# A change to a kernel

A Trainium2 kernel in raw Bass. Each change is traced through the code before it is run; then its result is given, and at the end why.

## The inputs

From the reference program:

~~~python
kernel_name = 'mk_xattn_ffn_d2_seqx_r8_3f48c3'
~~~

The reference program's inputs, by name, type and shape:

~~~text
x: float32 [16, 64, 512]
ctx_4096: float32 [16, 64, 512]
L0_ffn_U1: float32 [512, 128]
L0_ffn_V1: float32 [128, 2752]
L0_ffn_U2: float32 [1376, 128]
L0_ffn_V2: float32 [128, 512]
L0_ffn_b1: float32 [2752]
L0_ffn_b2: float32 [512]
L1_xattn_Wq: float32 [1536, 512]
L1_xattn_Wk: float32 [384, 512]
L1_xattn_Wv: float32 [384, 512]
L1_xattn_Wo: float32 [512, 1536]
L1_ffn_gate_w: float32 [16, 512]
L1_ffn_bias: float32 [16]
L1_ffn_Wg: float32 [16, 256, 512]
L1_ffn_Wu: float32 [16, 256, 512]
L1_ffn_Wd: float32 [16, 512, 256]
L1_ffn_Sg: float32 [256, 512]
L1_ffn_Su: float32 [256, 512]
L1_ffn_Sd: float32 [512, 256]
~~~

## The kernel

This version passes the check below. Parts that the changes do not touch are left out, as marked.

~~~python
from contextlib import ExitStack
import concourse.bass as bass
from concourse import mybir
F32 = mybir.dt.float32
I32 = mybir.dt.int32
U32 = mybir.dt.uint32
ALU = mybir.AluOpType
ACT = mybir.ActivationFunctionType
AX_X = mybir.AxisListType.X
P = 128
QD = 32
B, S, D = 16, 64, 512
T = B * S
J = T // P
KC = D // P
DH = 8
RANK, INTER = 128, 1376
NF = -(-INTER // P)
LASTF = INTER - (NF - 1) * P
G, HG, HD = 4, 4, 96
NQT = G * 3
E, I, TOPK = 16, 256, 4
EW = (KC + I // P) * D
COLS = (48, 48, 48, 48, E, E)
COL0 = (0, 48, 96, 144, 192, 208)
TW = 224
TILES = T * TOPK // P + E - 1
RING = 4
PIECES = EW // D
EARLY = 4
EPS = 1e-5
SCALE = float(HD) ** -0.5
def build(nc, x_d, ctx_d, ctxT_d, cst_d, u1_d, v1_d, u2_d, v2_d, b1_d, b2_d,
          wq_d, wk_d, wv_d, wo_d, gw_d, gb_d, we_d, ws_d, free_d, out_d):
    slot_d = nc.dram_tensor("slot_rows", ((P + 1) * P, D), F32, kind="Internal").ap()
    quads_d = slot_d.rearrange("(c a j) (b e) -> c b j a e", a=4, j=QD, b=4)
    id_d = nc.dram_tensor("slots", (P, 2 * P), F32, kind="Internal").ap()
    with ExitStack() as stack:
        def sb(name, shape, dt=F32):
            return stack.enter_context(nc.sbuf_tensor(name, shape, dt))
        def sem(name):
            return stack.enter_context(nc.semaphore(name))
# ... lines 43 to 45 left out
        r1 = sb("r1", [P, 8192])
        r3 = sb("r3", [P, 6144])
        r4 = sb("r4", [P, 3072])
        rq = sb("rq", [P, 8192])
        kv = sb("kv", [P, 14336])
        zrow = sb("zrow", [P, 2, D])
        ident, blk8, tri, ones = (cst[:, i * P:(i + 1) * P] for i in range(4))
# ... lines 53 to 59 left out
        part = cst[:, c0 + 144:c0 + 145]
        landed = cst[:, c0 + 153:c0 + 154]
        part4 = cst[:, c0 + 154:c0 + 155]
        ctxT = r1[:, 0:4096].rearrange("p (k t) -> p k t", k=KC)
        crow = r1[:, 4096:8192].rearrange("p (j d) -> p j d", j=J)
        wq = r1[:, 0:6144].rearrange("p (k m) -> p k m", k=KC)
        prob = r1[:, 6144:7168].rearrange("p (n u s) -> p n u s", n=2, u=4)
        probT = r1[:, 7168:8192].rearrange("p (n c) -> p n c", n=2)
        u1 = r3[:, 0:512].rearrange("p (k r) -> p k r", k=KC)
        v1 = r3[:, 512:512 + 2 * INTER]
        u2 = r3[:, 3264:3264 + NF * RANK].rearrange("p (c r) -> p c r", c=NF)
        v2 = r3[:, 4672:5184]
        b2 = r3[:, 5184:5696]
        b1 = r3[:, 5696:5696 + 2 * NF]
        wo = r3[:, 0:6144].rearrange("p (m d) -> p m d", m=NQT)
        ek = r4[:, 0:1024].rearrange("p (n d) -> p n d", n=2)
        eq = r4[:, 1024:2048].rearrange("p (n d) -> p n d", n=2)
        ekT = r4[:, 2048:3072].rearrange("p (n c) -> p n c", n=2)
        oT = r4[:, 0:3072].rearrange("p (n m t) -> p n m t", n=2, m=NQT)
        qT = rq[:, :].rearrange("p (n b h s) -> p n b h s", n=2, b=4, h=G * HG)
        hs = rq[:, 0:1024].rearrange("p (n t) -> p n t", n=2)
        ha = rq[:, 1024:2048].rearrange("p (n t) -> p n t", n=2)
        pT = rq[:, 2048:2560]
        oz = rq[:, 2560:3072]
        srec = rq[:, 3072:3584]
        sout = rq[:, 3584:4096]
        wk = rq[:, 4096:4096 + KC * G * HD].rearrange("p (k m) -> p k m", k=KC)
        wv = rq[:, 5632:5632 + KC * G * HD].rearrange("p (k m) -> p k m", k=KC)
        kT = kv[:, 0:8192].rearrange("p (g b s) -> p g b s", g=G, b=B)
        v = kv[:, 8192:14336].rearrange("p (b c) -> p b c", b=B)
        ering = kv[:, 0:RING * EW]
        wsh = r1[:, 0:EW]
        zs = r1[:, 3072:3072 + J * I].rearrange("p (j i) -> p j i", j=J)
        graw = kv[:, 8192:8192 + EARLY * D].rearrange("p (j d) -> p j d", j=EARLY)
        xrow = rq[:, 0:1024].rearrange("p (n d) -> p n d", n=2)
        xT = rq[:, 1024:2048].rearrange("p (n c) -> p n c", n=2)
# ... lines 96 to 140 left out
        wts = sb("wts", [P, P + 1])
        sidx = sb("sidx", [P, 2], I32)
        blank = rq[:, 7168:8192]
        ps = stack.enter_context(nc.psum_tensor("ps", [P, 8, 512], F32))
        nE = tb[:, 0, :]
        s_cst = sem("identity_and_blocks_loaded")
        s_tables = sem("count_constants_loaded")
        s_c = [sem(f"context_rows_loaded{j}") for j in range(J)]
        s_x = [sem(f"x_rows_loaded{j}") for j in range(J)]
        s_wk = sem("wk_loaded")
        s_wv = sem("wv_loaded")
        s_ct = [sem(f"ctxT_loaded{h}") for h in range(J // 2)]
        s_ffw = sem("ffn_weights_loaded")
        s_small = sem("gate_weights_loaded")
        s_wq = sem("wq_loaded")
        s_wo = sem("wo_loaded")
        s_ws = sem("shared_weights_loaded")
        s_ms = sem("memsets_done")
        s_idz = sem("slots_freed")
        s_pad = sem("free_rows_zeroed")
        chain_v = sem("vector_chain")
        chain_p = sem("pool_chain")
        s_stat = sem("stats_done")
        s_rstd = sem("rstd_done")
        s_ncm = sem("ctx_negmax_done")
        s_nmr = sem("x_shift_done")
        s_ek = sem("exp_k_done")
        s_eq = sem("exp_q_done")
        s_tr = sem("transposes_done")
        s_trc = sem("transposes_copied")
        s_kvs = sem("kvs_done")
# ... lines 172 to 176 left out
        s_xb = sem("x1_plus_b2_done")
        s_pr = sem("kv_projection_done")
        s_prc = sem("kv_projection_copied")
        s_pt = sem("rank_in_done")
        s_ptc = sem("rank_in_copied")
# ... lines 182 to 188 left out
        s_q = sem("q_done")
# ... lines 190 to 234 left out
        s_out = sem("output_started")
        ctx_units = []
        for h in range(2):
            ctx_units += [("v", j, 0) for j in range(4 * h, 4 * h + 4)]
            ctx_units += [("k", t, h, 0) for t in range(3)]
        lat_units = []
        for h in range(2):
            lat_units.append([("k", t, h, 1) for t in range(3)] + [("v", j, 1) for j in range(4 * h, 4 * h + 4)])
        prog = []
        fill = list(ctx_units)
        def unit():
            return ("kv", fill.pop(0))
        prog += [("a_stat", 0), ("a_stat", 1), ("a_prep", 0), ("a_t", 0), ("a_q", 0), ("a_prep", 1), unit(), ("a_stat", 2),
                 ("a_kvs", 0), ("a_t", 1), ("a_prep", 2), ("a_q", 1), unit(), ("a_stat", 3)]
        for j in range(J):
            prog += [("a_out", j), ("x1", j)]
            if j + 1 < J:
                prog.append(("a_kvs", j + 1))
            if j + 2 < J:
                prog += [("a_t", j + 2), ("a_q", j + 2)]
            prog.append(unit())
            if j >= 2:
                prog.append(("ln_z", 1, j - 2))
            if j >= 1:
                prog.append(("ln_stat", 1, j - 1))
            if j + 4 < J:
                prog.append(("a_stat", j + 4))
            if j + 3 < J:
                prog.append(("a_prep", j + 3))
            if j >= 3:
                prog.append(("ln_t", 1, j - 3))
            if j in (1, 3, 5, 6):
                prog.append(unit())
        prog += [("f_in", 0), ("ln_t", 1, J - 3)]
        for h in range(2):
            beside = {0: [(1, 6), (1, 7)], 1: [(2, j) for j in range(4)]}[h]
            for c in range(NF):
                prog.append(("f_gu", h, c))
                if h == 1 and c < 2:
                    prog += [("f_out", j) for j in ((1, 2), (3,))[c]]
                if c:
                    prog.append(("f_z", h, c - 1))
                i = c // 2
                if c % 2 == 0 and i < len(beside):
                    if beside[i] != (1, 6):
                        prog.append(("ln_stat", *beside[i]))
                if c % 2 == 1 and i < len(beside):
                    prog.append(("ln_z", *beside[i]))
                if c % 2 == 0 and 1 <= i <= len(beside):
                    prog.append(("ln_t", *beside[i - 1]))
            prog += [("f_z", h, NF - 1), ("f_oz", h)]
            if h == 0:
                prog.append(("f_in", 1))
            for j in (range(1), range(4, 8))[h]:
                prog.append(("f_out", j))
        for i, u in enumerate(lat_units[0]):
            if i < 4:
                prog.append(("ln_stat", 2, 4 + i))
            prog.append(("kv", u))
            if i < 4:
                prog.append(("ln_z", 2, 4 + i))
            if 1 <= i < 5:
                prog.append(("ln_t", 2, 3 + i))
        for i, u in enumerate(lat_units[1]):
            prog.append(("kv", u))
            if i in (1, 3, 5, 6):
                prog.append(("q", 0, (1, 3, 5, 6).index(i)))
        NU = 2 * B
        tail_of = ((10, 1, "ln_z"), (11, 2, "ln_t"), (12, 1, "gate"), (13, 1, "place"))
        WAY = [((7, 0, "op0"), (9, 0, "op1"), (9, 1, "ln_stat")) + tail_of,
               ((7, 0, "op0"), (8, 0, "op1"), (9, 1, "ln_stat")) + tail_of,
               ((6, 0, "op0"), (7, 0, "op1"), (7, 1, "ln_stat"), (8, 1, "ln_z"), (9, 2, "ln_t"), (9, 1, "gate"),
                (10, 1, "place"))]
        def way(n, place):
            here = [(what, 3, j) if what[:3] == "ln_" else (what, j)
                    for j in range(J) for off, at, what in WAY[(j >= 4) + (j >= 5)] if at == place and n == 4 * j + off]
            prog.extend(sorted(here, key=lambda step: step[0] != "ln_z"))
        BESIDE = {25: (0,), 28: (1,), 29: (2,)}
        since = len(prog)
        for n in range(NU + 1):
            if n < NU:
                prog.append(("s", n))
            prog += [("gate_v", step[1]) for step in prog[since:] if step[0] == "gate"]
            since = len(prog)
            for j in BESIDE.get(n, ()):
                prog.append(("sh_gu", j))
            if n < NU:
                prog.append(("pn", n))
            q, r = n // 8, n % 8
            if q < 3 and r % 2 == 0:
                prog.append(("q", q + 1, r // 2))
            way(n, 0)
            if 1 <= n <= NU:
                prog.append(("t", n - 1))
            way(n, 2)
            if 2 <= n <= NU + 1:
                prog.append(("pv", n - 2))
            way(n, 1)
        prog += [("sh_gu", 3), ("pv", NU - 1), ("ln_t", 3, J - 2), ("op0", J - 1), ("gate", J - 2), ("gate_v", J - 2)]
        prog += [("sh_silu", j) for j in range(EARLY)]
        prog += [("op1", J - 1), ("ln_stat", 3, J - 1), ("place", J - 2), ("sh_t", 0), ("sh_gu", 4), ("ln_z", 3, J - 1),
                 ("sh_d", 0), ("ln_t", 3, J - 1), ("sh_t", 1), ("sh_d", 1), ("gate", J - 1), ("gate_v", J - 1), ("sh_gu", 5),
                 ("sh_t", 2), ("place", J - 1), ("count",), ("route", 0), ("sh_gu", 6), ("route", 1), ("sh_t", 3),
                 ("sh_d", 2), ("sh_d", 3), ("sh_gu", 7), ("tables",), ("sh_t", 4), ("sh_t", 5), ("sh_d", 4),
                 ("sh_t", 6), ("sh_d", 5), ("sh_t", 7), ("sh_d", 6), ("sh_d", 7)]
        def order(kinds):
            return {step: i for i, step in enumerate(p for p in prog if p[0] in kinds)}
        TRN = order(("a_t", "ln_t", "t", "gate", "place", "count"))
        KVN = order(("kv",))
        LNN = order(("ln_z",))
        STN = order(("a_stat", "ln_stat"))
        block = stack.enter_context(nc.Block())
        def halves(unit):
            return slice(S * unit[-1], S * unit[-1] + S)
        def load_expert(sp, expert, at, landed):
            for c in range(PIECES):
                sp.dma_start(ering[:, bass.ds(at + c * D, D)],
                             we_d[bass.ds(expert, 1), :, c * D:(c + 1) * D].rearrange("a p n -> (a p) n")).then_inc(landed, 16)
        def load_block(eng, block_of, par, landed):
            for b in range(4):
                eng.dma_start(xrow[b * QD:(b + 1) * QD, par, :].rearrange("p (a e) -> p a e", a=4),
                              quads_d[bass.ds(block_of, 1), b, :, :, :].rearrange("x j a e -> (x j) a e")).then_inc(landed, 16)
        def shared_down(j):
            return ps[:, (6 if j < J - 2 else 0) + j % 2, :]
        @block.sync
        def _(sp):
            sp.dma_start(crow[:, 0, :], ctx_d[0:P, :]).then_inc(s_c[0], 16)
            sp.dma_start(cst[:, 0:2 * P], cst_d[:, 0:2 * P]).then_inc(s_cst, 16)
            for j in range(J):
                if j:
                    sp.dma_start(crow[:, j, :], ctx_d[j * P:(j + 1) * P, :]).then_inc(s_c[j], 16)
                sp.dma_start(xr[:, j, :], x_d[j * P:(j + 1) * P, :]).then_inc(s_x[j], 16)
                if j in (2, 4):
                    h = j // 2 + 1
                    sp.dma_start(ctxT[:, :, h * 256:(h + 1) * 256], ctxT_d[:, :, h * 256:(h + 1) * 256]).then_inc(s_ct[h], 16)
            sp.dma_start(u1, u1_d.rearrange("p (k r) -> p k r", k=KC)).then_inc(s_ffw, 16)
            sp.dma_start(v1, v1_d).then_inc(s_ffw, 16)
            sp.dma_start(u2, u2_d.rearrange("p (c r) -> p c r", c=NF)).then_inc(s_ffw, 16)
            sp.dma_start(v2, v2_d).then_inc(s_ffw, 16)
            sp.dma_start(b1, b1_d).then_inc(s_ffw, 16)
            sp.dma_start(b2, b2_d.to_broadcast((P, D))).then_inc(s_ffw, 16)
            sp.dma_start(gw[:, :, :], gw_d.rearrange("p (k e) -> p k e", k=KC)).then_inc(s_small, 16)
# ... lines 377 to 381 left out
                         zero[:, :].rearrange("p (a c) -> p a c", a=1).to_broadcast((P, D // P, P))).then_inc(s_pad, 16)
            sp.wait_ge(s_ms, 4)
            spans = slot_d[0:P * P, :].rearrange("(p r) d -> p (r d)", p=P).rearrange("p (a c) -> p a c", c=1024)
            for a in range(4):
                sp.dma_start(spans[:, 16 * a:16 * a + 16, :],
                             blank.rearrange("p (a c) -> p a c", a=1).to_broadcast((P, 16, 1024))).then_inc(s_fill, 16)
            sp.dma_start(slot_d[P * P:, :], blank[:, 0:D]).then_inc(s_fill, 16)
            sp.wait_ge(s_a, J)
            sp.wait_ge(s_ek, J)
            sp.wait_ge(s_ncm, J)
            sp.wait_ge(s_pr, len(ctx_units))
            sp.dma_start(wq, wq_d.rearrange("p (k m) -> p k m", k=KC)).then_inc(s_wq, 16)
            sp.wait_ge(s_fo, J)
            sp.wait_ge(s_xb, J)
            sp.wait_ge(s_act, 2 * NF)
            sp.dma_start(wo, wo_d.rearrange("p (m d) -> p m d", m=NQT)).then_inc(s_wo, 16)
            sp.wait_ge(s_q, 4 * G)
            sp.dma_start(wsh, ws_d).then_inc(s_ws, 16)
            sp.wait_ge(s_tabl, 1)
            sp.wait_ge(s_o, NU)
            first = sp.value_load(head[0:1, 0:1], min_val=0, max_val=E - 1)
            load_expert(sp, first, 0, s_wdma[0])
            loads = sp.value_load(head[0:1, 2:3], min_val=TOPK, max_val=E)
            second = sp.value_load(head[0:1, 1:2], min_val=0, max_val=E - 1)
            sp.wait_ge(s_tab, 1)
            for k in range(TOPK):
                sp.wait_ge(s_zs[k], 16 * J)
            for i in range(2):
                block_of = sp.value_load(tab[0:1, i:i + 1], min_val=0, max_val=P)
                load_block(sp, block_of, i, s_gx[i])
            load_expert(sp, second, EW, s_wdma[1])
# ... lines 413 to 428 left out
        def _(pool):
            def link(ins, n=[0]):
                n[0] += 1
                ins.then_inc(chain_p, 1)
                pool.wait_ge(chain_p, n[0])
# ... lines 434 to 439 left out
            def root(col):
                stats[0] += 1
                pool.wait_ge(s_stat, stats[0])
                link(pool.tensor_scalar(ve[:, col:col + 1], mv[:, col, 1:2], EPS, None, ALU.add))
                pool.tensor_tensor(rstd[:, col:col + 1], ve[:, col:col + 1], half[:, :], ALU.pow).then_inc(s_rstd, 1)
            def place_ids(j):
                for k in range(TOPK):
                    if j:
                        pool.wait_ge(s_sc[k], 16 * j)
                    pool.indirect_dma_start(
                        out=id_d.rearrange("a (b c) -> (a b) c", c=2),
                        out_offset=bass.IndirectOffsetOnAxis(ap=sloti[:, j, k:k + 1], axis=0),
                        in_=tokw[:, j, k, :], in_offset=None).then_inc(s_sc[k], 16)
            for step in prog:
                if step[0] == "a_stat":
                    root(step[1])
                elif step[0] == "x1":
                    j = step[1]
                    pool.wait_ge(s_ac, j + 1)
                    pool.tensor_tensor(xr[:, j, :], xr[:, j, :], sout, ALU.add).then_inc(s_x1, 1)
                elif step[0] == "ln_stat":
                    root(J * step[1] + step[2])
                    if step[1] == 3 and step[2] >= J - 2:
                        place_ids(step[2] - 2)
                elif step[0] == "ln_z" and step[1] == 1:
                    j = step[2]
                    if j == 0:
# ... lines 467 to 469 left out
                elif step[0] == "place":
                    j = step[1]
                    pool.wait_ge(s_sl, j + 1)
                    if j == 0:
                        pool.wait_ge(s_idz, 16)
                        pool.wait_ge(s_fill, 5 * 16)
                    pool.wait_ge(s_z, LNN[("ln_z", 3, j)] + 1)
                    for k in range(TOPK):
                        if j:
                            pool.wait_ge(s_zs[k], 16 * j)
                        pool.indirect_dma_start(
                            out=slot_d, out_offset=bass.IndirectOffsetOnAxis(ap=sloti[:, j, k:k + 1], axis=0),
                            in_=zrow[:, LNN[("ln_z", 3, j)] % 2, :], in_offset=None).then_inc(s_zs[k], 16)
                    if j < J - 4:
                        place_ids(j)
# ... lines 485 to 495 left out
            def add_rows(i, par, before):
                col = pool.value_load(tab[0:1, bass.ds(i, 1)], min_val=0, max_val=P)
                if not isinstance(i, int) or i >= 2:
                    pool.wait_ge(s_ys[par], i * 8 if par == 0 else i * 8 - 8)
                pool.tensor_copy(sidx[:, par:par + 1], ids[:, bass.ds(col, 1)]).then_inc(s_si, 1)
                if before is not None:
# ... lines 502 to 508 left out
            def rows_before(i):
                return pool.value_load(tab[0:1, bass.ds(i + COL0[3], 1)], min_val=16, max_val=8 * TILES + 16)
            tail = pool.value_load(head[0:1, 4:5], min_val=28, max_val=TILES - 3)
            for i in range(4):
# ... lines 513 to 521 left out
        def _(act):
            for h in range(2):
                act.dma_start(ctxT[:, :, h * 256:(h + 1) * 256], ctxT_d[:, :, h * 256:(h + 1) * 256]).then_inc(s_ct[h], 16)
                if h == 0:
                    act.dma_start(wv, wv_d.rearrange("p (k m) -> p k m", k=KC)).then_inc(s_wv, 16)
            act.dma_start(wk, wk_d.rearrange("p (k m) -> p k m", k=KC)).then_inc(s_wk, 16)
            act.wait_ge(s_ms, 2)
            act.activation(ssum[:, 0, :], zero[:, 0:4], ACT.Exp)
            def copied(step, dst):
                n = TRN[step]
                act.wait_ge(s_tr, n + 1)
                act.copy(dst, ps[:, n % 2, :] if len(dst.shape) == 2 else
                         ps[:, n % 2, :].rearrange("p (k t) -> p k t", k=KC)).then_inc(s_trc, 1)
            for step in prog:
# ... lines 536 to 547 left out
                    act.wait_ge(s_nmr, j + 1)
                    if j >= 2:
                        act.wait_ge(s_a, j - 1)
                    act.activation(eq[:, j % 2, :], xr[:, j, :], ACT.Exp, bias=nmr[:, j:j + 1],
                                   scale=rstd[:, j:j + 1]).then_inc(s_eq, 1)
                elif kind == "a_t":
                    j = step[1]
                    if j >= 2:
                        act.wait_ge(s_kvs, j - 1)
                    copied(step, ekT[:, j % 2, :])
                elif kind == "ln_t":
                    copied(step, zT[:, :, step[2] * P:(step[2] + 1) * P])
                elif kind == "kv":
                    unit = step[1]
                    n = KVN[step]
                    bank = ps[:, 6 + n % 2, :]
                    act.wait_ge(s_pr, n + 1)
                    if unit[0] == "k":
                        _, t, h, _ = unit
                        bs = slice(8 * h, 8 * h + 8)
                        act.copy(kT[0:HD, t, bs, halves(unit)],
                                 bank[0:HD, :].rearrange("p (b s) -> p b s", b=8))
                        act.copy(kT[32 * t:32 * t + 32, 3, bs, halves(unit)],
                                 bank[HD:P, :].rearrange("p (b s) -> p b s", b=8)).then_inc(s_prc, 1)
                    else:
                        j = unit[1]
                        act.copy(v[halves(unit), 2 * j, :], bank[0:S, 0:G * HD])
                        act.copy(v[halves(unit), 2 * j + 1, :], bank[S:P, 0:G * HD]).then_inc(s_prc, 1)
                elif kind == "f_in":
                    h = step[1]
                    act.wait_ge(s_pt, h + 1)
                    act.copy(pT, ps[:, 7, :]).then_inc(s_ptc, 1)
                elif kind == "f_gu":
                    _, h, c = step
                    n = h * NF + c
                    m = P if c < NF - 1 else LASTF
                    if n == 0:
                        act.wait_ge(s_ffw, 6 * 16)
# ... lines 586 to 593 left out
                elif kind == "q":
# ... lines 595 to 597 left out
                    act.wait_ge(s_q, 4 * q + g + 1)
                    act.copy(qT[0:HD, q % 2, :, 4 * g:4 * g + 3, :].rearrange("p b h s -> p h b s"),
                             ps[0:HD, 4:6, :].rearrange("p a b -> p (a b)")[:, 0:768]
                             .rearrange("p (h b s) -> p h b s", h=3, b=4)).then_inc(s_qca, 1)
                elif kind == "s":
# ... lines 603 to 623 left out
                elif kind in ("place", "count"):
                    n = TRN[step]
                    act.wait_ge(s_tr, n + 1)
                    if kind == "count":
                        act.copy(nE, ps[:, n % 2, 0:E]).then_inc(s_trc, 1)
                    else:
                        if step[1]:
                            act.wait_ge(s_sl, step[1])
                        act.copy(pos[:, :], ps[:, n % 2, 0:E]).then_inc(s_trc, 1)
                elif kind == "sh_gu":
                    j = step[1]
                    act.wait_ge(s_hg, j + 1)
                    if j < EARLY:
                        act.copy(graw[:, j, :], ps[:, 4 + j % 2, :]).then_inc(s_hraw, 1)
                    else:
                        act.wait_ge(s_hz, j - 1)
                        act.activation(sg[:, j % 2, :], ps[:, 4 + j % 2, 0:I], ACT.Silu).then_inc(s_hsil, 1)
# ... lines 641 to 653 left out
            def z_copy(i, par):
                act.wait_ge(s_tz, i + 1)
                act.copy(zgT[:, par, :], ps[:, 2 + par, 0:I]).then_inc(s_tzc, 1)
            def silu(i, par):
                act.wait_ge(s_eg, i + 1)
                act.activation(sg[:, par, :], ps[:, 4 + par, 0:I], ACT.Silu).then_inc(s_esil, 1)
            def x_load(i, par):
                block_of = act.value_load(tab[0:1, bass.ds(i, 1)], min_val=0, max_val=P)
                act.wait_ge(s_txc, i - 1)
                load_block(act, block_of, par, s_gx[par])
# ... lines 664 to 666 left out
            def act_step(i, par, more=True):
                z_copy(i - 1, 1 - par)
                if more:
                    x_load(i + 3, 1 - par)
                silu(i, par)
# ... lines 672 to 694 left out
        def _(dve):
            count = [0]
            def link(ins):
                count[0] += 1
                ins.then_inc(chain_v, 1)
                dve.wait_ge(chain_v, count[0])
            def probs(n):
                dve.wait_ge(s_p, n + 1)
                link(dve.reciprocal(srs[:, n % 4, :], ssum[:, n % 4, :]))
                dve.tensor_tensor(prob[:, n % 2, :, :], prob[:, n % 2, :, :],
                                  srs[:, n % 4, :].rearrange("p (u a) -> p u a", a=1).to_broadcast((P, 4, P)),
                                  ALU.mult).then_inc(s_pn, 1)
            def pick(row, j, to):
                link(dve.tensor_tensor(ohs[:, :, :], onehot[:, j, :, :],
                                       row.rearrange("p (a e) -> p a e", a=1).to_broadcast((P, TOPK, E)), ALU.mult))
                link(dve.tensor_reduce(to, ohs[:, :, :], AX_X, ALU.add))
# ... lines 711 to 713 left out
            eu = tt[:, 2 * E:3 * E]
            def chosen(to, row, op, key, values):
                link(dve.scalar_tensor_tensor(hit, row, key, values, op, ALU.mult))
                return dve.tensor_reduce(to, hit, AX_X, ALU.add)
# ... lines 718 to 755 left out
            def turn(i, par):
                dve.wait_ge(s_gx[par], i * 32 + (64 if par == 0 else 32))
                if not isinstance(i, int) or i >= 2:
                    dve.wait_ge(s_eg, i - 1)
                dve.transpose(xT[:, par, :].rearrange("p (k a j) -> p a k j", k=KC, a=4),
                              xrow[:, par, :].rearrange("p (a k i) -> p a k i", a=4, k=KC)).then_inc(s_txc, 1)
            def stat(col, src):
                link(dve.bn_stats(st[:, col % 2, :], src))
                dve.bn_aggr(mv[:, col, :], st[:, col % 2, :]).then_inc(s_stat, 1)
            for step in prog:
# ... lines 766 to 797 left out
                elif kind == "ln_stat":
# ... lines 799 to 801 left out
                    else:
                        dve.wait_ge(s_x2 if layer == 2 else s_x3, j + 1)
                    stat(J * layer + j, xr[:, j, :])
                elif kind == "ln_z":
                    _, layer, j = step
                    n = LNN[step]
                    col = J * layer + j
                    dve.wait_ge(s_stat, STN[("ln_stat", layer, j)] + 1)
                    dve.wait_ge(s_rstd, STN[("ln_stat", layer, j)] + 1)
                    if n >= 2:
                        old = [p for p in prog if p[0] == "ln_z"][n - 2]
# ... lines 813 to 852 left out
                elif kind == "pv":
# ... lines 854 to 864 left out
                    for t in range(3):
                        c = dve.tensor_copy(dst[HD:P, :, t, :], src[32 * t:32 * t + 32, :, 3, :])
                    c.then_inc(s_oc, 1)
                elif kind == "op1":
# ... lines 869 to 926 left out
            def mul(i, par):
                dve.wait_ge(s_esil, i + 1)
                dve.tensor_tensor(zg[:, par, :], ps[:, 4 + par, I:2 * I], sg[:, par, :], ALU.mult).then_inc(s_ez, 1)
            def column(i):
                return dve.value_load(tab[0:1, bass.ds(i, 1)], min_val=0, max_val=P)
            def y_copy(i, par):
                col = column(i)
                dve.wait_ge(s_ed, i + 2)
                if not isinstance(i, int) or i >= 2:
                    dve.wait_ge(s_ys[par], i * 8 if par == 0 else i * 8 - 8)
                dve.tensor_scalar(yrow[:, par, :], ps[:, 6 + par, :], wts[:, bass.ds(col, 1)], None,
                                  ALU.mult).then_inc(s_yc, 1)
# ... lines 939 to 962 left out
        def _(pe):
            pe.wait_ge(s_cst, 16)
            def tbank(step):
                n = TRN[step]
                if n >= 2:
                    pe.wait_ge(s_trc, n - 1)
                return ps[:, n % 2, :]
            def transposes(bank, src, n):
                for c in range(n):
                    mm = pe.transpose(bank[:, c * P:(c + 1) * P], src[:, c * P:(c + 1) * P], ident)
                return mm
            def normed(layer, j):
                pe.wait_ge(s_trc, TRN[("ln_t", layer, j)] + 1)
            def dense(out, lhs, rhs, n):
                for k in range(n):
                    mm = pe.matmul(out, lhs(k), rhs(k), start=(k == 0), stop=(k == n - 1))
                return mm
            for step in prog:
                kind = step[0]
# ... lines 982 to 985 left out
                elif kind == "a_kvs":
# ... lines 987 to 989 left out
                    if j >= 2:
                        pe.wait_ge(s_kvm, j - 1)
                    dense(ps[:, 2 + j % 2, 0:P], lambda k: ekT[:, j % 2, k * P:(k + 1) * P],
                          lambda k: ctxT[:, k, j * P:(j + 1) * P], KC).then_inc(s_kvs, 1)
                elif kind == "a_out":
                    j = step[1]
                    pe.wait_ge(s_kvm, j + 1)
                    pe.wait_ge(s_eq, j + 1)
                    if j:
                        pe.wait_ge(s_ac, j)
                    pe.matmul(ps[:, 4, :], kvm[:, j % 2, :], eq[:, j % 2, :], start=True, stop=True)
                    pe.matmul(ps[:, 5, :], blk8, eq[:, j % 2, :], start=True, stop=True).then_inc(s_a, 1)
                elif kind == "kv":
                    unit = step[1]
                    n = KVN[step]
                    lat = unit[-1]
                    src = zT if lat else ctxT
                    js = range(4 * unit[2], 4 * unit[2] + 4) if unit[0] == "k" else (unit[1],)
                    if n >= 2:
                        pe.wait_ge(s_prc, n - 1)
                    if n == len(ctx_units):
                        pe.wait_ge(s_x2, J)
                    if lat:
                        for j in js:
                            normed(2, j)
                    else:
                        for j in js[::2]:
                            pe.wait_ge(s_ct[j // 2], 16)
                    if unit[0] == "k":
                        pe.wait_ge(s_wk, 16)
                        t, h = unit[1:3]
                        dense(ps[:, 6 + n % 2, :], lambda k: wk[:, k, t * P:(t + 1) * P],
                              lambda k: src[:, k, h * 512:(h + 1) * 512], KC).then_inc(s_pr, 1)
                    else:
                        pe.wait_ge(s_wv, 16)
                        j = unit[1]
                        dense(ps[:, 6 + n % 2, 0:G * HD], lambda k: src[:, k, j * P:(j + 1) * P],
                              lambda k: wv[:, k, :], KC).then_inc(s_pr, 1)
                elif kind == "ln_t":
                    n = LNN[("ln_z", *step[1:])]
                    pe.wait_ge(s_z, n + 1)
                    transposes(tbank(step), zrow[:, n % 2, :], KC).then_inc(s_tr, 1)
                elif kind == "f_in":
                    h = step[1]
                    for j in range(4 * h, 4 * h + 4):
                        normed(1, j)
                    if h == 0:
                        pe.wait_ge(s_ffw, 6 * 16)
                        pe.wait_ge(s_prc, len(ctx_units))
                    else:
                        pe.wait_ge(s_ptc, 1)
                    dense(ps[:, 7, :], lambda k: u1[:, k, :], lambda k: zT[:, k, h * 512:(h + 1) * 512], KC)\
                        .then_inc(s_pt, 1)
                elif kind == "f_gu":
                    _, h, c = step
                    n = h * NF + c
                    m = P if c < NF - 1 else LASTF
                    pe.wait_ge(s_ptc, h + 1)
                    if n == 0:
# ... lines 1049 to 1055 left out
                elif kind == "f_z":
                    _, h, c = step
                    n = h * NF + c
                    m = P if c < NF - 1 else LASTF
                    pe.wait_ge(s_act, n + 1)
                    if (h, c) == (1, 0):
# ... lines 1062 to 1074 left out
                elif kind == "q":
                    _, q, g = step
                    n = 4 * q + g
                    if n == 0:
                        pe.wait_ge(s_wq, 16)
                        pe.wait_ge(s_act, 2 * NF)
                    else:
                        pe.wait_ge(s_qca, n)
                        pe.wait_ge(s_qcv, n)
                    normed(2, 2 * q)
                    normed(2, 2 * q + 1)
                    for t in range(3):
                        mm = dense(ps[:, 4 + t // 2, 256 * (t % 2):256 * (t % 2) + 256],
                                   lambda k: wq[:, k, (3 * g + t) * P:(3 * g + t + 1) * P],
                                   lambda k: zT[:, k, 256 * q:256 * q + 256], KC)
                    mm.then_inc(s_q, 1)
                elif kind == "s":
                    n = step[1]
                    b, hf = divmod(n, 2)
                    q = b // 4
                    if n == 0:
                        pe.wait_ge(s_prc, len(ctx_units) + 14)
                    pe.wait_ge(s_qca, 4 * q + 2 * hf + 2)
                    pe.wait_ge(s_qcv, 4 * q + 2 * hf + 2)
                    if n >= 2:
                        pe.wait_ge(s_p, n - 1)
                    for u in range(4):
                        g = 2 * hf + u // 2
                        h0 = 4 * g + 2 * (u % 2)
                        mm = pe.matmul(ps[:, 2 + n % 2, u * P:(u + 1) * P],
                                       qT[0:HD, q % 2, b % 4, h0:h0 + 2, :].rearrange("p h s -> p (h s)"), kT[0:HD, g, b, :],
                                       start=True, stop=True)
                    mm.then_inc(s_s, 1)
                elif kind == "t":
                    n = step[1]
                    pe.wait_ge(s_pn, n + 1)
                    transposes(tbank(step), prob[:, n % 2, :, :].rearrange("p u s -> p (u s)"), 4).then_inc(s_tr, 1)
                elif kind == "pv":
                    n = step[1]
                    b, hf = divmod(n, 2)
                    pe.wait_ge(s_trc, TRN[("t", n)] + 1)
                    if n:
                        pe.wait_ge(s_oc, n)
                    for g in range(2):
                        c0 = HD * (2 * hf + g)
                        mm = pe.matmul(ps[0:HD, 6, 256 * g:256 * g + 256], v[:, b, c0:c0 + HD],
                                       probT[:, n % 2, 256 * g:256 * g + 256], start=True, stop=True)
                    mm.then_inc(s_o, 1)
                elif kind in ("op0", "op1"):
                    j = step[1]
                    pe.wait_ge(s_oc, 4 * j + (3 if kind == "op0" else 4))
                    if kind == "op0":
                        if j == 0:
                            pe.wait_ge(s_wo, 16)
                        else:
                            pe.wait_ge(s_x3, j)
                    for m in range(NQT // 2 * int(kind[2]), NQT // 2 * (int(kind[2]) + 1)):
                        mm = pe.matmul(ps[:, 7, :], oT[:, j % 2, m, :], wo[:, m, :], start=(m == 0), stop=(m == NQT - 1))
                    if kind == "op1":
                        mm.then_inc(s_op, 1)
                elif kind == "gate":
                    j = step[1]
                    normed(3, j)
                    pe.wait_ge(s_small, 32)
                    dense(tbank(step)[:, 0:E], lambda k: zT[:, k, j * P:(j + 1) * P], lambda k: gw[:, k, :], KC)\
                        .then_inc(s_tr, 1)
                elif kind == "place":
                    j = step[1]
                    pe.wait_ge(s_mk, j + 1)
                    if j == 0:
                        pe.wait_ge(s_ms, 3)
                        pe.wait_ge(s_tables, 16)
                    bank = tbank(step)
                    pe.matmul(bank[:, 0:E], tri, mask[:, j, :], start=True, stop=False)
                    pe.matmul(bank[:, 0:E], ones, mcum[:, j, :], start=False, stop=True).then_inc(s_tr, 1)
                elif kind == "count":
                    pe.wait_ge(s_mk, J)
                    pe.matmul(tbank(step)[:, 0:E], ones, mcum[:, J, :], start=True, stop=True).then_inc(s_tr, 1)
                elif kind == "sh_gu":
# ... lines 1154 to 1162 left out
                    normed(3, j)
                    dense(ps[:, 4 + j % 2, :], lambda k: zT[:, k, j * P:(j + 1) * P],
                          lambda k: wsh[:, k * D:(k + 1) * D], KC).then_inc(s_hg, 1)
                elif kind == "sh_t":
                    j = step[1]
# ... lines 1168 to 1173 left out
                elif kind == "tables":
                    pe.wait_ge(s_tabc, 1)
                    pe.wait_ge(s_trc, len(TRN))
                    for c in range(6):
                        mm = pe.matmul(ps[0:1, 1, COL0[c]:COL0[c] + COLS[c]], cols[:, c:c + 1], ident[:, 0:COLS[c]],
                                       start=True, stop=True)
                    mm.then_inc(s_tabt, 1)
                elif kind == "sh_d" and step[1] < J - 1:
# ... lines 1182 to 1188 left out
                    if j == J - 2:
                        pe.wait_ge(s_trc, len(TRN))
                    dense(shared_down(j), lambda c: zgT[:, j % 2, c * P:(c + 1) * P],
                          lambda c: wsh[:, (KC + c) * D:(KC + c + 1) * D], I // P).then_inc(s_hd, 1)
            def last_down():
                j = J - 1
                pe.wait_ge(s_htc, j + 1)
                dense(shared_down(j), lambda c: zgT[:, j % 2, c * P:(c + 1) * P],
                      lambda c: wsh[:, (KC + c) * D:(KC + c + 1) * D], I // P).then_inc(s_hd, 1)
            def up(sem, value):
                if not isinstance(value, int) or value > 0:
                    pe.wait_ge(sem, value)
            def slot_of(i):
                return pe.value_load(tab[0:1, bass.ds(i + 96, 1)], min_val=0, max_val=(RING - 1) * EW)
            def load_of(i):
                return pe.value_load(tab[0:1, bass.ds(i + 48, 1)], min_val=1, max_val=E)
            def gate_up(i, par, load, at):
                pe.wait_ge(s_w, load)
                pe.wait_ge(s_txc, i + 1)
                up(s_ez, i - 1)
                dense(ps[:, 4 + par, :], lambda k: xT[:, par, k * P:(k + 1) * P],
                      lambda k: ering[:, bass.ds(at + k * D, D)], KC).then_inc(s_eg, 1)
            def act_in(i, par, copied):
                pe.wait_ge(s_ez, i + 1)
                up(s_tzc, copied)
                transposes(ps[:, 2 + par, :], zg[:, par, :], I // P).then_inc(s_tz, 1)
            def down(i, par, copied, at):
                pe.wait_ge(s_tzc, i + 1)
                up(s_yc, copied)
                dense(ps[:, 6 + par, :], lambda c: zgT[:, par, c * P:(c + 1) * P],
                      lambda c: ering[:, bass.ds(at + (KC + c) * D, D)], I // P).then_inc(s_ed, 1)
            pe.wait_ge(s_tabl, 1)
            pe.wait_ge(s_tab, 1)
            first = load_of(0), slot_of(0)
            last_down()
            def pe_step(i, par, copied=None):
                old = slot_of(i - 2)
                load, at = load_of(i), slot_of(i)
                down(i - 2, par, i - 3 if copied is None else copied, old)
                act_in(i - 1, 1 - par, i - 2)
                gate_up(i, par, load, at)
# ... lines 1230 to 1259 left out
_INS = ["x", "ctx", "ctxT", "consts", "U1", "V1", "U2", "V2", "b1", "b2", "Wq", "Wk", "Wv", "Wo",
        "gate", "bias", "experts", "shared", "free_slots"]
def kernel(**inputs):
# ... lines 1263 to 1268 left out
    def chunks(w):
        n = w.shape[0] // P
        return np.ascontiguousarray(w.reshape(n, P, -1).transpose(1, 0, 2).reshape(P, -1))
    order = []
    for g in range(G):
# ... lines 1274 to 1301 left out
    def expert(g, u, d, quads=False):
        gu = np.concatenate([g.T, u.T], axis=1)
        if quads:
            gu = gu.reshape(4, KC, QD, 2 * I).transpose(1, 0, 2, 3)
        gu = gu.reshape(KC, P, 2 * I)
        return np.concatenate([gu.transpose(1, 0, 2).reshape(P, -1), chunks(d.T)], axis=1)
# ... lines 1308 to 1322 left out
    for name in _INS:
        arr = np.ascontiguousarray(host[name])
        arrays[f"in_{name}"] = arr
        args.append(nc.dram_tensor(f"in_{name}", arr.shape, _mybir.dt.from_np(arr.dtype), kind="ExternalInput").ap())
    out = nc.dram_tensor("out", (T + P, D), F32, kind="ExternalOutput").ap()
# ... lines 1328 to 1331 left out
~~~

## The check

Each version is built for the chip and then run in the instruction-level simulator with its race detector on. The run must end, and the outputs must be finite and agree with the reference within bounds. A version can fail by a data race, a semaphore race, a deadlock, NaN or inf, wrong values, a read of memory that it has not written, or a refusal by the build. The simulator fills memory that was never written with NaN and refuses most reads of bytes that still belong to an earlier tile.

## Change 1, to the kernel above

~~~diff
--- before.py
+++ after.py
@@ -287,6 +287,7 @@
                 prog.append(("f_in", 1))
             for j in (range(1), range(4, 8))[h]:
                 prog.append(("f_out", j))
+        prog.append(("q", 0, 0))
         for i, u in enumerate(lat_units[0]):
             if i < 4:
                 prog.append(("ln_stat", 2, 4 + i))
@@ -295,10 +296,8 @@
                 prog.append(("ln_z", 2, 4 + i))
             if 1 <= i < 5:
                 prog.append(("ln_t", 2, 3 + i))
-        for i, u in enumerate(lat_units[1]):
-            prog.append(("kv", u))
-            if i in (1, 3, 5, 6):
-                prog.append(("q", 0, (1, 3, 5, 6).index(i)))
+            if i in (2, 4, 6):
+                prog.append(("q", 0, i // 2))
         NU = 2 * B
         tail_of = ((10, 1, "ln_z"), (11, 2, "ln_t"), (12, 1, "gate"), (13, 1, "place"))
         WAY = [((7, 0, "op0"), (9, 0, "op1"), (9, 1, "ln_stat")) + tail_of,
@@ -308,7 +307,7 @@
         def way(n, place):
             here = [(what, 3, j) if what[:3] == "ln_" else (what, j)
                     for j in range(J) for off, at, what in WAY[(j >= 4) + (j >= 5)] if at == place and n == 4 * j + off]
-            prog.extend(sorted(here, key=lambda step: step[0] != "ln_z"))
+            prog.extend(sorted(here, key=lambda step: ("ln_z", "ln_stat").index(step[0]) if step[0] in ("ln_z", "ln_stat") else 2))
         BESIDE = {25: (0,), 28: (1,), 29: (2,)}
         since = len(prog)
         for n in range(NU + 1):
@@ -316,6 +315,8 @@
                 prog.append(("s", n))
             prog += [("gate_v", step[1]) for step in prog[since:] if step[0] == "gate"]
             since = len(prog)
+            if n < len(lat_units[1]):
+                prog.append(("kv", lat_units[1][n]))
             for j in BESIDE.get(n, ()):
                 prog.append(("sh_gu", j))
             if n < NU:
@@ -354,6 +355,9 @@
             for b in range(4):
                 eng.dma_start(xrow[b * QD:(b + 1) * QD, par, :].rearrange("p (a e) -> p a e", a=4),
                               quads_d[bass.ds(block_of, 1), b, :, :, :].rearrange("x j a e -> (x j) a e")).then_inc(landed, 16)
+        EARLY_KV = len(ctx_units) + len(lat_units[0])
+        def kv_bank(n):
+            return ps[:, 6 + n % 2 if n < EARLY_KV else 7, :]
         def shared_down(j):
             return ps[:, (6 if j < J - 2 else 0) + j % 2, :]
         @block.sync
@@ -560,7 +564,7 @@
                 elif kind == "kv":
                     unit = step[1]
                     n = KVN[step]
-                    bank = ps[:, 6 + n % 2, :]
+                    bank = kv_bank(n)
                     act.wait_ge(s_pr, n + 1)
                     if unit[0] == "k":
                         _, t, h, _ = unit
@@ -1006,7 +1010,7 @@
                     src = zT if lat else ctxT
                     js = range(4 * unit[2], 4 * unit[2] + 4) if unit[0] == "k" else (unit[1],)
                     if n >= 2:
-                        pe.wait_ge(s_prc, n - 1)
+                        pe.wait_ge(s_prc, n - 1 if n < EARLY_KV else n)
                     if n == len(ctx_units):
                         pe.wait_ge(s_x2, J)
                     if lat:
@@ -1018,12 +1022,12 @@
                     if unit[0] == "k":
                         pe.wait_ge(s_wk, 16)
                         t, h = unit[1:3]
-                        dense(ps[:, 6 + n % 2, :], lambda k: wk[:, k, t * P:(t + 1) * P],
+                        dense(kv_bank(n), lambda k: wk[:, k, t * P:(t + 1) * P],
                               lambda k: src[:, k, h * 512:(h + 1) * 512], KC).then_inc(s_pr, 1)
                     else:
                         pe.wait_ge(s_wv, 16)
                         j = unit[1]
-                        dense(ps[:, 6 + n % 2, 0:G * HD], lambda k: src[:, k, j * P:(j + 1) * P],
+                        dense(kv_bank(n)[:, 0:G * HD], lambda k: src[:, k, j * P:(j + 1) * P],
                               lambda k: wv[:, k, :], KC).then_inc(s_pr, 1)
                 elif kind == "ln_t":
                     n = LNN[("ln_z", *step[1:])]
@@ -1092,8 +1096,8 @@
                     n = step[1]
                     b, hf = divmod(n, 2)
                     q = b // 4
-                    if n == 0:
-                        pe.wait_ge(s_prc, len(ctx_units) + 14)
+                    if n in (0, B):
+                        pe.wait_ge(s_prc, EARLY_KV if n == 0 else len(KVN))
                     pe.wait_ge(s_qca, 4 * q + 2 * hf + 2)
                     pe.wait_ge(s_qcv, 4 * q + 2 * hf + 2)
                     if n >= 2:
@@ -1126,6 +1130,7 @@
                     if kind == "op0":
                         if j == 0:
                             pe.wait_ge(s_wo, 16)
+                            pe.wait_ge(s_prc, len(KVN))
                         else:
                             pe.wait_ge(s_x3, j)
                     for m in range(NQT // 2 * int(kind[2]), NQT // 2 * (int(kind[2]) + 1)):
~~~

### Trace

1. Hunks in order.
- h1: adds `("q", 0, 0)` after the FFN. It touches PSUM banks 4 and 5, `wq`, `zT` and `qT[:, 0]`.
- h2: places q(0,1..3) at i = 2, 4, 6 of `lat_units[0]` and removes the separate loop over `lat_units[1]`.
- h3: changes the sort key in `way`, so `ln_z` comes first, then `ln_stat`, then the rest.
- h4: for n = 0..6 of the attention loop, `("kv", lat_units[1][n])` follows `("s", n)`.
- h5: adds `EARLY_KV` and `kv_bank`. h6, h8 and h9: ACT and PE take the bank from `kv_bank`.
- h7: the PE wait on `s_prc` becomes n for late units.
- h10: s(0) waits `EARLY_KV`, and s(16) waits `len(KVN)`.
- h11: op0(0) also waits `s_prc >= len(KVN)`.

2. Counts. `ctx_units` has 2 * (4 + 3) = 14 entries and each list in `lat_units` has 7, so EARLY_KV = 21 and `len(KVN)` = 28. The old wait `len(ctx_units) + 14` was also 28. Each kv step on ACT increments `s_prc` once, so 21 and 28 are reachable. The late units are KVN 21..27: n = 0, 1, 2 are k with t = 0, 1, 2 and h = 1, and n = 3..6 are v with j = 4..7.

3. Bank of the late units. Unit 20 uses bank 6 (20 % 2 = 0), and units 21..27 use bank 7. Unit 21 waits `s_prc >= 21`, so the copies of units 0..20 are done, including unit 19 in bank 7. Each later unit n waits for n copies, so its predecessor has left bank 7. pv writes bank 6. Before pv(0), s(0) has waited `s_prc >= 21`, so the copy of unit 20 out of bank 6 has completed. op0 writes bank 7, and its first issue at n = 7 waits for 28. The bank side closes with these waits.

4. Do the early scores read `kT` or `v` that are still being written? s(0)..s(15) read `kT[0:HD, g, b, :]` with b = 0..7. The late k units have h = 1 and write `bs = slice(8, 16)`. The late v units write b = 8..15. s(16), the first with b = 8, waits `s_prc >= 28`, and pv(16) follows it on PE. The destinations are safe.

5. Is the order of the q steps kept? q(0,0), then (0,1), (0,2), (0,3) at i = 2, 4, 6, then (1,0) at n = 0. `s_q`, `s_qca` and `s_qcv` count in that order. q(0,0) waits `s_wq` and `s_act >= 2 * NF`, and its columns of `zT` are covered by `normed(2, 0)` and `normed(2, 1)`. Their ln_t steps precede it, in the h = 1 FFN loop. The banks of f_z and f_out are in left-out lines, so bank conflicts of the moved q(0,0) cannot be judged here.

6. What do the late units read? PE reads `wk[:, k, t * P:(t + 1) * P]` and `wv[:, k, :]`. The definitions are `wk = rq[:, 4096:4096 + KC * G * HD]`, which is rq columns 4096..5631, and `wv = rq[:, 5632:...]`, which is 5632..7167. `qT = rq[:, :].rearrange("p (n b h s) -> ...", n=2, b=4, h=16)` shares the same buffer. Its stride over n is 4 * 16 * 64 = 4096, so `qT[:, 0]` is columns 0..4095 and `qT[:, 1]` is 4096..8191. Who writes `qT[:, 1]`, and when?

7. The attention loop appends `("q", q + 1, r // 2)` at n = 0, 2, 4, 6, which is q(1,0) to q(1,3). ACT executes `act.copy(qT[0:HD, q % 2, :, 4 * g:4 * g + 3, :]...)`. For q(1,0) that is partitions 0..95, columns 4096 + 1024 * b + 0..191 for b = 0..3:
- b = 0: 4096..4287, inside `wk[:, 0, 0:192]`.
- b = 1: 5120..5311, inside wk. Relative column 1024 is k = 2, m = 256, so this is `wk[:, 2, 256:384]` and the start of k = 3.
- b = 2: 6144..6335, inside wv.
- b = 3: 7168..7359, past wv.
In the old program all seven late kv steps preceded s(0) and so preceded q(1,0) on PE. The copy's wait `s_q >= 5` therefore proved that the wk and wv reads were over.

8. New sequence by hand.
- n = 0: s(0), kv 21 (t = 0), pn(0), q(1,0).
- n = 1: s(1), kv 22 (t = 1), pn(1), t(0).
- n = 2: s(2), kv 23 (t = 2), pn(2), q(1,1), and so on.
- n = 3..6: kv 24..27, all reading `wv`, with q(1,2) at n = 4 and q(1,3) after kv 27 at n = 6.
PE issues q(1,0), whose last matmul raises `s_q` to 5. ACT then copies into `rq` from column 4096. PE meanwhile goes on to s(1) and kv 22.

9. Does any wait order kv 22 against that copy? s(1) waits `s_qca >= 0 + 2 + 2 = 4`, which q(0,3) meets. q(1,0) is the fifth. kv 22 waits `s_prc >= 22`, given by the ACT copy of kv 21, which precedes the q(1,0) copy in ACT's walk. So PE does not wait for the q(1,0) copy. In the other direction, the printed copy waits only `s_q >= 4 * q + g + 1 = 5`, which kv 22 does not provide. Lines 595 to 597 before it are left out. The diff does not touch them, and no printed line orders this pair.

10. The footprints intersect. kv 22 reads `wk[:, 2, 128:256]` and `wk[:, 0, 128:256]`, that is columns 4224..4351 for k = 0, all 128 partitions. The ACT write covers 4096..4287 on partitions 0..95, so columns 4224..4287 are shared. A write and a read of one SBUF range on two engines have no edge. The overview of the Trainium skill calls unsynchronised concurrent access to the same memory a real hazard, because the engines run in parallel.

11. Later units fare worse. kv 23 waits `s_prc >= 23`, which ACT gives after its q(1,0) copy, so this pair is ordered, but `wk[:, 2, 256:384]` already holds query data. `wv` columns 6144..6335 are overwritten before kv 24. The K and V rows of batches 8..15 would be finite but wrong. That shows only at the output comparison.

12. Remaining places. The sort key in h3 gives ranks 0, 1, 2 and drops no step. Each compute engine walks the same `prog`. The extra waits at s(16) and op0(0) are met after n = 6, so no cycle shows in the printed lines.

13. Weighing. The unordered pair is the ACT write of `qT[:, 1]` against the PE read of `wk` in kv 22, and it is met at n = 1. The overwritten weights also guarantee wrong K and V, but those appear only in the final values. With the race detector on, the expected first failure is a data race on `rq`, with wrong values as the second candidate.

Verdict before the run: it fails with a data race (chance of passing: 3 in 100).

### Result

The version failed with a data race.

~~~text
RaceCondition: Single-core race (core 0)
WRITE(rq) without proper synchronization with prior op READ(rq) which is PE instruction #383, but this WRITE is only synchronized with PE instructions through #378.
Prior Instruction I-4625 :  PE Matmult wait:S[wk_loaded]>=16 out=[dt.float32@ps_set+3584:[[4096, 128], [1, 512]]] in=[dt.float32@zT_set+512:[[4096, 128], [1, 512]], dt.float32@rq_set+4224:[[8192, 128], [1, 128]]] start_tensor_calc=True stop_tensor_calc=False tile_size=(128, 128) tile_position=(0, 0) 
Current Instruction I-2654 : DVE TensorCopy wait:S[q_done]>=5 out=[dt.float32@rq_set+4288:[[8192, 32], [1024, 4], [1, 64]]] in=[dt.float32@ps_set+395264:[[4096, 32], [1, 256]]] 
~~~

## Trying a fix

Steps 8 to 10 found this fault. The prior read at `rq` 4224 is kv 22 on `wk[:, 0, 128:256]`. The current write is the DVE twin of the ACT copy, 4288..4351 for b = 0, and `q_done` >= 5 covers PE only through #378, before #383.

~~~diff
--- before.py
+++ after.py
@@ -323,5 +323,7 @@
                 prog.append(("pn", n))
             q, r = n // 8, n % 8
-            if q < 3 and r % 2 == 0:
+            if n in (6, 7):
+                prog += [("q", 1, 2 * (n - 6) + g) for g in range(2)]
+            elif 1 <= q < 3 and r % 2 == 0:
                 prog.append(("q", q + 1, r // 2))
             way(n, 0)
~~~

q(1,0) now follows kv 27 on PE, so `s_q` >= 5 also proves the last `wk` and `wv` reads. The q order stays the same. s(8) needs 6 query copies and s(9) needs 8; all 8 are placed by n = 7. Late K and V are awaited at s(16). The risk is a left-out wait tied to the old q places, or a fault hidden behind this one. Chance of passing: 85 in 100.

The patched version passed the check.

The run confirms that holding q(1,0..3) back to n = 6 and 7 ends the race in the simulator; the patched version was not run on a chip. The patch cures the fault: kv 27, the last reader of `wv`, precedes q(1,0) on PE. It gives up the spread of q(1,0..3) over n = 0, 2, 4 and 6, while all late kv units stay in the attention loop.

## Why change 1 failed

A wait for `s_q >= 5` covers the PE work issued up to the end of q(1,0). Before the change all kv units preceded it, so the same wait released the copies into `qT[:, 1]` only after the weight reads. A chip would be harmed (not run): the skill's overview page calls unsynchronised access to the same memory a real hazard, and by the code's order kv 23 onward would read overwritten weights.

The trace in hindsight. The trace's forecast was right. Steps 6 to 9 decided it. Step 1 is right on what the hunks do but misnumbers them from "h6, h8 and h9" on: the diff has ten hunks, with both PE uses of `kv_bank` in the eighth, s(0) in the ninth and op0 in the tenth. Step 13's "The unordered pair is the ACT write" names the wrong writer for the report, which gives a DVE copy whose code is left out. The ACT copy overlaps the same read at 4224..4287 and is likely racy too, not reported. Step 9 leaned on left-out lines before the ACT copy. Step 5 left the FFN banks open; the patched version keeps q(0,0) where the change put it and passed, so the check finds no conflict there. The overwritten weights for kv 23 onward are absent from the patched version, since every late kv unit now reads before the first copy into `qT[:, 1]`.

To carry over. When matmuls are moved later past a step whose result is copied into an aliased buffer, compare the column ranges of the moved operands with every engine's copy, and check that some wait before each overlapping copy covers the moved reads, either through the semaphore it already waits on or through another.
